# A change to a kernel

A Trainium2 kernel in raw Bass. Each change is traced through the code before it is run; then its result is given, and at the end why.

## The inputs

From the reference program:

~~~python
kernel_name = 'mk_recurrent_d1_jaxref_r8_e7a584'
_drawn_inputs = setup_inputs
def setup_inputs(seed: int=0):
    np.random.seed(seed)
    _w = jnp.asarray
    def _L0_attn_setup():
        import jax, jax.numpy as jnp
        import numpy as np
        DIM = 512
        N_HEADS = 32
        HEAD_DIM = DIM // N_HEADS
        key = jax.random.key(seed)
        k0, k1, k2, k3, k4 = jax.random.split(key, 5)
        B, T = (2, 256)
        x = jax.random.normal(k0, (B, T, DIM), dtype=jnp.float32)
        s = 1.0 / np.sqrt(DIM)
        wq = jax.random.normal(k1, (DIM, DIM), dtype=jnp.float32) * s
        wk = jax.random.normal(k2, (DIM, HEAD_DIM), dtype=jnp.float32) * s
        wv = jax.random.normal(k3, (DIM, HEAD_DIM), dtype=jnp.float32) * s
        wo = jax.random.normal(k4, (DIM, DIM), dtype=jnp.float32) * s
        return {'x': x, 'wq': wq, 'wk': wk, 'wv': wv, 'wo': wo}
    _L0_attn_in = _L0_attn_setup()
    def _L0_ffn_setup():
        import jax, jax.numpy as jnp
        import numpy as np
        THRESHOLD = 3.0
        def _ste_quant_rows(a):
            scale = jnp.max(jnp.abs(a), axis=-1, keepdims=True) / 127.0
            scale = jnp.maximum(scale, 1e-08)
            q = jnp.clip(jnp.round(a / scale), -127.0, 127.0) * scale
            return a + jax.lax.stop_gradient(q - a)
        def _linear8bit(x, W, b):
            col_max = jnp.max(jnp.abs(x), axis=tuple(range(x.ndim - 1)))
            outlier = col_max > THRESHOLD
            x_in = jnp.where(outlier, 0.0, x)
            x_out = jnp.where(outlier, x, 0.0)
            y = _ste_quant_rows(x_in) @ _ste_quant_rows(W).T
            y = y + x_out @ W.T + b
            return y
        key = jax.random.key(seed)
        k1, k2, k3, k4, k5 = jax.random.split(key, 5)
        dim1, dim2 = (512, 2048)
        x = jax.random.normal(k1, (4, 256, dim1), dtype=jnp.float32)
        W1 = jax.random.normal(k2, (dim2, dim1), dtype=jnp.float32) * 0.02
        b1 = jax.random.normal(k3, (dim2,), dtype=jnp.float32) * 0.01
        W2 = jax.random.normal(k4, (dim1, dim2), dtype=jnp.float32) * 0.02
        b2 = jax.random.normal(k5, (dim1,), dtype=jnp.float32) * 0.01
        return {'x': x, 'W1': W1, 'b1': b1, 'W2': W2, 'b2': b2}
    _L0_ffn_in = _L0_ffn_setup()
    _d = {'L0_attn_x': _L0_attn_in['x'], 'L0_attn_wq': _L0_attn_in['wq'], 'L0_attn_wk': _L0_attn_in['wk'], 'L0_attn_wv': _L0_attn_in['wv'], 'L0_attn_wo': _L0_attn_in['wo'], 'L0_ffn_W1': _L0_ffn_in['W1'], 'L0_ffn_b1': _L0_ffn_in['b1'], 'L0_ffn_W2': _L0_ffn_in['W2'], 'L0_ffn_b2': _L0_ffn_in['b2']}
    _x0 = _d['L0_attn_x']
    _d['L0_attn_x'] = jax.random.normal(jax.random.fold_in(jax.random.key(seed), 1), (4, 512, 512), dtype=_x0.dtype)
    del _x0
    return _d
def setup_inputs(seed=0):
    import zlib
    import numpy as np
    out = dict(_drawn_inputs(seed))
    spreads = {}
    factors = {'L0_ffn_b1': 64.0, 'L0_ffn_b2': 62.185}
    for name, (base, spread) in spreads.items():
        noise = np.random.default_rng([zlib.crc32(name.encode()), seed]).standard_normal(out[name].shape)
        drawn = base * np.exp(spread * noise) if base else spread * noise
        out[name] = jnp.asarray(drawn.astype(out[name].dtype))
    for name, factor in factors.items():
        out[name] = (out[name] * factor).astype(out[name].dtype)
    return out
~~~

## The kernel

This version passes the check below. Parts that the changes do not touch are left out, as marked.

~~~python
from contextlib import ExitStack
import concourse.bass as bass
from concourse import mybir
ALU = mybir.AluOpType
ACT = mybir.ActivationFunctionType
AX_X = mybir.AxisListType.X
F32 = mybir.dt.float32
F32R = mybir.dt.float32r
BF16 = mybir.dt.bfloat16
P = 128
BANK = 512
LN_EPS = 1e-5
THRESHOLD = 3.0
QMAX = 127.0
SCALE_MIN = 1e-8
MAGIC = 12582912.0
SPARE, RUN, STEP = 100, 5, 2.0 ** 25
def block_layernorm_attention_ffn(nc, x, wq, wk, wv, wo, W1, b1, W2, b2, out):
    B, T, D = x.shape
# ... lines 20 to 22 left out
    N = B * T
    KT = D // P
    NT = N // P
    QT = T // P
# ... lines 27 to 39 left out
    w1q_d = nc.dram_tensor("w1_rounded_scratch", (2, P, D), F32, kind="Internal").ap()
    w2p_d = nc.dram_tensor("w2_parts_scratch", (FT, 2, P, D), F32, kind="Internal").ap()
    with ExitStack() as whole:
        def sem(name):
            return whole.enter_context(nc.semaphore(name))
        def sb_in(ctx):
            return lambda name, shape, dt=F32: ctx.enter_context(nc.sbuf_tensor(name, shape, dt))
        sb = sb_in(whole)
        ps = whole.enter_context(nc.psum_tensor("ps", [P, 8, BANK], F32))
# ... lines 49 to 52 left out
        big_h = sb("big_h", [P, KT, N], F32R)
        big_l = sb("big_l", [P, KT, N], F32R)
# ... lines 55 to 63 left out
        sa = sb_in(attn_ctx)
# ... lines 65 to 69 left out
        stack = [sa("stack0", [P, NPAIR, T], F32R)]
        later_q = sa("later_q", [P, P])
        def fill_spare(i):
            spare = slice(6 * HD, P)
            return nc.gpsimd.tensor_copy(stack[i][spare, :, :].rearrange("r h (j k) -> r (h j) k", k=P),
                                         later_q[spare, :].rearrange("r (o k) -> r o k", o=1)
                                         .broadcast_to([P - 6 * HD, NPAIR * QT, P]))
# ... lines 77 to 82 stand in the diff
        wql = su("wql", [P, KT, D], F32R)
        xth = [su(f"xth{i}", [P, KT, BANK], F32R) for i in range(2)]
        xtl_1 = su("xtl1", [P, KT, BANK], F32R)
# ... lines 86 to 92 stand in the diff
        wkvh, wkvl = w1h_0, w1l_0
        wq_in = [ob[:, 0, :], ob[:, 1, :], w1t_0[:, :], magic_row[:, :]]
        wo_in = xa[:, 0:KT, :]
        kvf, kvh = ob[:, 0, :], ob[:, 1, :]
        diag = w1t_0[:, 0:KT * P // 2].bitcast(BF16).rearrange("p (c k) -> p c k", k=P)
        bnst = sp_("bnst", [P, NT, 6])
        mv = sp_("mv", [P, NT, 2])
        ve = sp_("ve", [P, NT])
        sd = sp_("sd", [P, NT])
# ... lines 102 to 110 stand in the diff
        X_LOADED = 16
        s_x = [None] + [sem(f"x_loaded{g}") for g in range(1, B)]
        s_wload = {n: sem(f"{n}_loaded") for n in ("wo", "wkv", "b1")}
        s_wq = sem("wq_loaded")
        s_wkvz = sem("wkv_zeroed")
        s_pool = sem("pool_step")
        s_const = sem("constants_ready")
# ... lines 118 to 123 left out
        s_pa = sem("a_bank_full")
        s_pah = sem("a_bank_high_taken")
        s_paf = sem("a_bank_free")
# ... lines 127 to 130 left out
        s_magc = sem("column_magic_ready")
# ... lines 132 to 143 left out
        a_order = [("t", 0, k) for k in range(KT)]
        for g in range(B - 1):
            at = 3 if g + 2 < B else 2
            a_order += [("kv", g, 0)] + [("q", g, k) for k in range(at)]
            a_order += [("t", g + 1, k) for k in range(KT)]
# ... lines 149 to 162 stand in the diff
            return rows[:, :, :].rearrange("p k (o n) -> p k o n", o=1).broadcast_to([P, KT, 6, HD])
        def tiles_of(part):
            if part < 2:
                return slice(QT // 2 * part, QT // 2 * (part + 1))
            return slice(QT * (part - 1), QT * part)
        def rows_of(g):
            return slice(QT * (g % 2), QT * (g % 2 + 1))
        pool_steps = [0]
        def score_keys(pool, g):
            low = slice(4 * HD, 6 * HD)
            pool.wait_ge(s_pah, high_at[("kv", g, 0)] + 1)
            pool_steps[0] += 1
            nc.gpsimd.tensor_tensor(kvh[low, :], kvf[low, :], kvh[low, :], ALU.subtract).then_inc(s_pool, 1)
            pool.wait_ge(s_pool, pool_steps[0])
            for p in range(2):
                pool_steps[0] += 1
                nc.gpsimd.tensor_tensor(km[:, g, p, :], kvh, cols[:, p:p + 1].broadcast_to([P, T]),
                                        ALU.mult).then_inc(s_pool, 1)
            pool.wait_ge(s_pool, pool_steps[0])
            for p in range(2):
                nc.gpsimd.tensor_tensor(ks[:, g, p, :], km[:, g, p, :].bitcast(F32),
                                        cols[:, 2 + p:3 + p].broadcast_to([P, T]), ALU.add).then_inc(s_ks, 1)
# ... lines 185 to 194 left out
        with nc.Block() as block:
            @block.sync
            def _(sp):
# ... lines 198 to 211 left out
                sp.dma_start(b1_in[:, :], b1.rearrange("(f p) -> f p", p=P)).then_inc(s_wload["b1"], 16)
                for g in range(B):
# ... lines 214 to 216 left out
                    if g + 2 <= B:
                        sp.wait_ge(s_xns, 16 * (g + 1))
                        sp.wait_ge(s_pa, a_at[("t", g, KT - 1)] + 1)
# ... lines 220 to 223 left out
                    if g == 1:
                        sp.wait_ge(s_paf, a_at[("q", 0, 0)] + 1)
                        stack_queries(sp, 0)
                sp.wait_ge(s_xns, 16 * B)
            @block.gpsimd
            def _(pool):
                def step(ins):
                    pool_steps[0] += 1
                    ins.then_inc(s_pool, 1)
                    pool.wait_ge(s_pool, pool_steps[0])
# ... lines 234 to 236 left out
                nc.gpsimd.affine_select(out=ident[:, :], in_=ident[:, :], compare_op=ALU.is_equal, fill=0.0,
                                        base=0, pattern=[[-1, P]], channel_multiplier=1).then_inc(s_const, 1)
# ... lines 239 to 253 left out
                nc.gpsimd.memset(vones[:, :, :, :], 1.0).then_inc(s_const, 1)
                nc.gpsimd.memset(ones_b[:, :], 1.0)
                pool.wait_ge(s_const, 1)
                nc.gpsimd.tensor_copy(ident_b[:, :], ident[:, :]).then_inc(s_const, 1)
# ... lines 258 to 271 left out
                for k in range(KT):
                    pool.wait_ge(s_wh, 2 + KT + k + 1)
                    nc.gpsimd.tensor_tensor(wol[:, k, :], wo_in[:, k, :], woh[:, k, :].bitcast(F32),
                                            ALU.subtract).then_inc(s_wl, 1)
                pool.wait_ge(s_wl, 2 + KT + KT)
            IDENT_READY, COLS_READY, ALL_READY = 1, 2, 3
            @block.scalar
            def _(act):
# ... lines 280 to 283 left out
                def normalize(g):
                    act.wait_ge(s_sh, g + 1)
                    for i in range(QT * g, QT * (g + 1) if g else QT // 2):
                        rows = xa[:, i % (2 * QT), :]
                        nc.scalar.activation(rows, rows, ACT.Identity, bias=shift[:, i:i + 1],
                                             scale=rstd[:, i:i + 1]).then_inc(s_xn, 1)
                def high(use, dst):
                    n = a_at[use]
                    act.wait_ge(s_pa, n + 1)
                    nc.scalar.copy(dst, ps[:, n % 8, :]).then_inc(s_pah, 1)
# ... lines 294 to 297 left out
                nc.scalar.copy(keys_of(wkvh), repeated(wk_in)).then_inc(s_wh, 1)
                nc.scalar.copy(wkvh[:, :, 7 * HD:P], wv_in[:, :, :]).then_inc(s_wh, 1)
                act.wait_ge(s_wq, 16 * KT)
                for k in range(KT // 2):
                    nc.scalar.copy(wqh[:, k, :], wq_in[k]).then_inc(s_wh, 1)
                for kind, g, k in a_order:
                    if kind == "t":
# ... lines 305 to 307 left out
                        if g == 0 and k == KT - 1:
                            for w in range(KT // 2, KT):
                                nc.scalar.copy(wqh[:, w, :], wq_in[w]).then_inc(s_wh, 1)
                        if k == KT - 1 and g + 1 < B:
                            deviation(g + 2)
                    if kind == "kv":
                        n = a_at[("kv", g, 0)]
                        act.wait_ge(s_pa, n + 1)
                        act.wait_ge(s_wl, 2 + KT)
                        if g:
                            act.wait_ge(s_pa, a_at[("v", g - 1, 0)] + 1)
                            act.wait_ge(s_ks, 2 * g)
                        nc.scalar.copy(kvf, ps[:, n % 8, :])
                        nc.scalar.copy(kvh.bitcast(F32R), ps[:, n % 8, :]).then_inc(s_pah, 1)
# ... lines 322 to 325 left out
                    if (kind, g, k) in (("t", LAST, KT - 1), ("q", LAST - 1, 2)):
                        act.wait_ge(s_wload["wo"], 16)
                        for w in ((0, 1) if kind == "t" else (2, 3)):
                            nc.scalar.copy(woh[:, w, :], wo_in[:, w, :]).then_inc(s_wh, 1)
            @block.vector
            def _(dve):
                steps = [0]
                def step(ins):
                    steps[0] += 1
                    ins.then_inc(s_dve, 1)
                    dve.wait_ge(s_dve, steps[0])
                def layernorm(part):
# ... lines 338 to 355 left out
                    if part != 1:
                        nc.vector.scalar_tensor_tensor(out=shift[:, r], in0=mv[:, r, 0], scalar=-1.0, in1=rstd[:, r],
                                                       op0=ALU.mult, op1=ALU.mult).then_inc(s_sh, 1)
                    else:
                        dve.wait_ge(s_xn, QT // 2)
                        for i in range(QT // 2, QT):
                            nc.vector.tensor_scalar(xa[:, i, :], xa[:, i, :], mv[:, i, 0:1], rstd[:, i:i + 1],
                                                    ALU.subtract, ALU.mult).then_inc(s_xn, 1)
                def weight_low(dst, src, hi, n):
                    dve.wait_ge(s_wh, n)
                    nc.vector.tensor_tensor(dst, src, hi.bitcast(F32), ALU.subtract).then_inc(s_wl, 1)
                def low(use, dst, hi, freed):
                    n = a_at[use]
                    dve.wait_ge(s_pah, high_at[use] + 1)
                    nc.vector.tensor_tensor(dst, ps[:, n % 8, :], hi.bitcast(F32), ALU.subtract).then_inc(s_paf, freed)
# ... lines 371 to 376 left out
                for kind, g, k in a_order:
                    n = a_at[(kind, g, k)]
                    if kind == "t":
                        dve.wait_ge(s_pah, high_at[("t", g, k)] + 1)
                        if g >= 2:
                            dve.wait_ge(s_qkv, g - 1)
                        nc.vector.tensor_tensor(xtl[g % 2][:, k, :], ps[:, n % 8, :],
                                                xth[g % 2][:, k, :].bitcast(F32), ALU.subtract).then_inc(s_tl, 1)
# ... lines 385 to 387 left out
                        if k == KT - 1:
                            if g + 1 < B:
                                layernorm(g + 2)
                            for j in range(0, KT, 2):
                                first = a_at[("t", g, j)] % 8
                                nc.vector.tensor_reduce(colmax[:, j:j + 2, g], ps[:, first:first + 2, :], AX_X,
                                                        ALU.max, apply_absolute_value=True).then_inc(s_paf, 2)
# ... lines 395 to 397 left out
                    if kind == "v":
                        if g == 0:
                            dve.wait_ge(s_const, COLS_READY)
                        dve.wait_ge(s_pa, n + 1)
                        nc.vector.tensor_copy(vones[:, g, :, 0:HD],
                                              ps[:, n % 8, :].rearrange("p (j c) -> p j c", c=P)[:, :, P - HD:P]
                                              ).then_inc(s_paf, 1)
# ... lines 405 to 419 stand in the diff
                def bank(use):
                    n = a_at[use]
                    if n >= 8:
                        pe.wait_ge(s_paf, n - 7)
                    return ps[:, n % 8, :]
                def three(dst, lh, ll, rh, rl, ready=None, weights=None):
                    for n in range(3 * KT):
                        if n % 3 == 0 and ready is not None:
                            pe.wait_ge(s_tl, ready + n // 3)
                        if n % 3 == 0 and weights is not None:
                            pe.wait_ge(s_wl, weights + n // 3)
                        last = product(pe, dst, n, lh, ll, rh, rl)
                    return last
                for kind, g, k in a_order:
                    xh, xl = xth[g % 2], xtl[g % 2]
                    dst = bank((kind, g, k))
                    if kind == "t":
                        if g == 0:
                            if k:
                                continue
                            for j in range(QT):
                                pe.wait_ge(s_xn, j + 1)
                                for f in range(KT):
                                    last = nc.tensor.transpose(ps[:, f, P * j:P * (j + 1)], xa[:, j, P * f:P * (f + 1)],
                                                               ident[:, :])
                                    if j == QT - 1:
                                        last.then_inc(s_pa, 1)
# ... lines 447 to 452 left out
                        last.then_inc(s_pa, 1)
                    if kind == "kv":
# ... lines 455 to 457 left out
                        three(dst, lambda k: wkvh[:, k, :], lambda k: wkvl[:, k, :],
                              lambda k: xh[:, k, :], lambda k: xl[:, k, :],
                              ready=KT * g + 1).then_inc(s_pa, 1)
                    if kind == "q":
                        c = slice(P * k, P * (k + 1))
                        three(dst, lambda k: wqh[:, k, c], lambda k: wql[:, k, c],
                              lambda k: xh[:, k, :], lambda k: xl[:, k, :],
                              weights=2 + 1 if g == 0 and k == 0 else None).then_inc(s_pa, 1)
                    if kind == "v":
                        pe.wait_ge(s_pah, high_at[("kv", g, 0)] + 1)
# ... lines 468 to 471 left out
                                last.then_inc(s_qkv, 1)
                        last.then_inc(s_pa, 1)
# ... lines 474 to 479 stand in the diff
        probs = [sa(f"probs{p}", [P, NP_]) for p in range(2)]
        stack += [sa(f"stack{i}", [P, NPAIR, T], F32R) for i in (1, 2)]
        P_OFF = [NPAIR * sum(T - P * j for j in range(k)) for k in range(QT)]
        rowmax = sa("rowmax", [P, 2, QT + 2, HPF])
        row_hl = sa("row_hl", [P, 2, QT, 2, HPF])
        ta = sa("ta", [P, T // 32, 32])
        tb = sa("tb", [P, T // 32, 32])
# ... lines 487 to 493 left out
        tail_rows = sa("tail_rows", [P, 2, D])
        w1_rec = sa("w1_rec", [P, 2])
        xs = sa("xs", [P, 3])
        MAXB, STB, PVB, MISCB = (0, 1, 2), (3, 4, 5), 6, 7
        NMAX, NST = len(MAXB), len(STB)
        CH = 24
        FOUR = KT + 2
        PIECES = [[(0, True, 0, 2)], [(1, False, 0, 2), (1, True, 0, 2)], [(2, False, 0, 2)],
# ... lines 502 to 552 left out
        STEPS = CH * (U + 3) + LAG
        PV_AT = {11: (0, 0), 16: (0, 1), 22: (1, 0), 27: (1, 1)}
        NORM_AT = {19: 0, 27: 1, 30: 2, 33: 3}
        SHARE_AT, HIGH_AT, LOW_AT = 30, 34, 33
        XLOAD_AT, XMASK_AT, XSCALE_AT, XROUND_AT, XBACK_AT, XSTORE_AT = -1, 15, 21, 25, 26, 30
# ... lines 558 to 567 stand in the diff
        EVENLY = (3, 7, 12, 16)
        PROJECT_AT = spread_over([(j, EVENLY) for j in range(QT)])
        PROJECT_NEXT_TO_LAST = spread_over([(0, EVENLY), (1, EVENLY), (2, (0, 2, 4, 6)), (2, (8, 10, 12, 14))])
        PROJECT_LAST = {CH + 4 + n: divmod(n, QT)[::-1] for n in range(QT * KT)}
        def scored(g):
            t = g - CH - LAG
            return divmod(t, CH) if 0 <= t < CH * U else (-1, -1)
# ... lines 575 to 580 left out
        def projected(g, after=0):
# ... lines 582 to 597 left out
        def tail_tile(g, after=0):
# ... lines 599 to 601 left out
        for g in range(STEPS):
            if maximized(g, MAX_AT) >= FOUR - 1:
                misc.append(("m", maximized(g, MAX_AT), 0))
            b, j, k = projected(g)
            if b >= 0 and k == 0:
                misc.append(("o", b, j))
        misc_at = {use: n for n, use in enumerate(misc)}
# ... lines 609 to 615 stand in the diff
                ring.append(use)
            if g == CH * FOUR - 1:
                MISC_BEFORE = banks_at[MISCB]
        def ring_free(engine, use):
            if use:
                kind, i = use
# ... lines 622 to 634 left out
        with nc.Block() as block:
            def evict(act, b, j):
# ... lines 637 to 640 left out
                nc.scalar.copy(projected_rows(i), ps[:, bank_of(("o", b, j)), :]).then_inc(s_ob, 1)
            def quantize_x(dve, i, part):
# ... lines 643 to 655 left out
                if part == 3:
                    dve.wait_ge(s_xst, 3 * i + 3)
                    nc.vector.scalar_tensor_tensor(out=xm[:, :], in0=xi[:, :], scalar=xs[:, 0:1],
                                                   in1=magic_row[:, :], op0=ALU.mult,
                                                   op1=ALU.add).then_inc(s_xt, 1)
            @block.sync
            def _(sp):
# ... lines 663 to 670 stand in the diff
                        sp.wait_ge(s_z, u + 1)
                    sp.wait_ge(s_mh, u + 1)
                    sp.dma_start(stack[u % 3][6 * HD:6 * HD + 4, :, :].bitcast(F32),
# ... lines 674 to 717 left out
                sp.wait_ge(s_xes, 16 * NT)
            @block.gpsimd
            def _(pool):
# ... lines 721 to 732 stand in the diff
                        pool.wait_ge(s_pah, high_at[("magic", 0, 0)] + 1)
                    if u >= 0:
                        pool.wait_ge(s_xl, 16 * (u + 1))
                        if u:
                            pool.wait_ge(s_xes, 16 * u)
                        nc.gpsimd.tensor_tensor(xm[:, :], xi[:, :], inlier_row[:, :],
                                                ALU.mult).then_inc(s_xm, 1)
                    u = unit_at(g, XROUND_AT)
                    if u >= 0:
                        pool.wait_ge(s_xt, u + 1)
                        nc.gpsimd.tensor_tensor(xm[:, :], xm[:, :], magic_row[:, :],
                                                ALU.subtract).then_inc(s_xr, 1)
                    if unit_at(g, W1_ROUND_AT) == U - 1:
                        pool.wait_ge(s_w1m, 1)
                        nc.gpsimd.tensor_tensor(w1t_0[:, :], w1t_0[:, :], magic_row[:, :],
                                                ALU.subtract).then_inc(s_w1r, 1)
                    u = unit_at(g, SHARE_AT)
                    if u >= 0:
                        pool.wait_ge(s_d2, 3 * u + 2)
                        for p, t in ((0, ta), (1, tb)):
                            r = rec[:, p, :].rearrange("p (a o) -> p a o", o=1).broadcast_to([P, T // 32, HD])
                            nc.gpsimd.tensor_tensor(ta[:, :, HD * p:HD * (p + 1)], t[:, :, 0:HD], r,
                                                    ALU.mult).then_inc(s_nm, 1)
                    u = unit_at(g, LOW_AT)
                    if u >= 0:
                        pool.wait_ge(s_ah, u + 1)
                        nc.gpsimd.tensor_tensor(attended(big_l, u), tb[:, :, :].rearrange("p a b -> p (a b)"),
                                                attended(big_h, u).bitcast(F32), ALU.subtract).then_inc(s_al, 1)
                    u, s_ = scored(g)
                    p, i = divmod(s_, NB)
                    if u >= 0 and s_ < 2 * NB and i + 1 in KT_END:
                        kt = KT_END.index(i + 1)
                        pool.wait_ge(s_exp, 2 * NB * u + NB * p + KT_END[kt])
                        w = T - P * kt
                        d = probs[p][:, P_OFF[kt]:P_OFF[kt] + NPAIR * w].rearrange(
                            "p (h q) -> p h q", h=NPAIR)[:, :, 0:P]
                        nc.gpsimd.affine_select(out=d, in_=d, compare_op=ALU.is_ge, fill=0.0, base=0,
                                                pattern=[[0, NPAIR], [1, P]],
                                                channel_multiplier=-1).then_inc(s_msk, 1)
# ... lines 772 to 778 stand in the diff
                        nc.scalar.copy(magic_row[:, :], full)
                        nc.scalar.mul(inlier_row[:, :], full, 1.0 / MAGIC).then_inc(s_pah, 1)
                    if kind == "kv":
# ... lines 782 to 796 stand in the diff
                            late_evicted(use)
                    u, s_ = scored(g)
                    if 0 <= u < U and s_ < 2 * NB:
                        n = 2 * NB * u + s_
                        p, i = divmod(s_, NB)
                        kt, h0, nh = BANKS[i]
# ... lines 803 to 809 stand in the diff
                        o = P_OFF[kt] + h0 * w
                        nc.scalar.activation(probs[p][:, o:o + nh * w], ps[:, STB[n % NST], 0:nh * w],
                                             ACT.Exp).then_inc(s_exp, 1)
                    u = unit_at(g, HIGH_AT)
                    if u >= 0:
                        act.wait_ge(s_d2, 3 * (u + 1))
                        nc.scalar.copy(attended(big_h, u),
# ... lines 817 to 821 left out
                    if maximized(g, MAX_AT + 1) >= 0:
# ... lines 823 to 826 left out
                        nc.scalar.copy(mhl[:, :], ps[0:2 * HPF, maxima_bank(u), :]).then_inc(s_mh, 1)
                    if unit_at(g, W1_HIGH_AT) == U - 1:
                        act.wait_ge(s_w1t, 1)
                        nc.scalar.copy(flat[0], ps[:, STB[0], :]).then_inc(s_w1hi, 1)
# ... lines 831 to 834 left out
                    if i >= 0:
                        act.wait_ge(s_tt, i + 1)
                        nc.scalar.copy(big_h[:, :, P * i:P * (i + 1)],
# ... lines 838 to 843 stand in the diff
                    ins.then_inc(s_d2, 1)
                    if wait:
                        dve.wait_ge(s_d2, steps[0])
                def normalize(u, part):
                    if part == 0:
# ... lines 849 to 851 left out
                        nc.vector.transpose(ta[:, :, :].rearrange("p a b -> p (a b)"),
                                            ps[:, PVB, :]).then_inc(s_pvf, 1)
                    if part == 1:
# ... lines 855 to 857 left out
                        nc.vector.transpose(tb[:, :, :].rearrange("p a b -> p (a b)"),
                                            ps[:, PVB, :]).then_inc(s_pvf, 1)
                    if part == 2:
                        dve.wait_ge(s_pvf, 2 * u + 2)
                        step(nc.vector.reciprocal(rec[:, 0, :], ta[:, :, HD]), False)
                        step(nc.vector.reciprocal(rec[:, 1, :], tb[:, :, HD]))
                    if part == 3:
                        dve.wait_ge(s_nm, 2 * (u + 1))
# ... lines 866 to 871 stand in the diff
                        if c == 0 and u >= 2:
                            dve.wait_ge(s_mt, X_LOADED + u - 1)
                        dve.wait_ge(s_max, g + 1)
                        bank, mine = ps[:, ring_at["p", g][0], :], rowmax[:, u % 2, :, :]
                        if m == 3:
                            src = bank.rearrange("p (s a k) -> p s a k", s=2, a=2)
                            dst = mine[:, QT:QT + 2, :].rearrange("p s (a h) -> p s a h", a=2)[:, :, :, hp]
                        else:
                            qt, _, p0, npar = PIECES[m][0]
# ... lines 881 to 883 left out
                        nc.vector.tensor_reduce(dst, src, AX_X, ALU.max).then_inc(s_red, 1)
# ... lines 885 to 895 left out
                    if i >= 0:
                        dve.wait_ge(s_xh, i + 1)
                        nc.vector.tensor_tensor(big_l[:, :, P * i:P * (i + 1)],
                                                ps[:, MAXB[i % NMAX], :].rearrange("p (k t) -> p k t", k=KT),
                                                big_h[:, :, P * i:P * (i + 1)].bitcast(F32),
                                                ALU.subtract).then_inc(s_xlo, 1)
# ... lines 902 to 923 left out
                    if unit_at(g, W1_LOW_AT) == U - 1:
                        dve.wait_ge(s_w1hi, 1)
                        dve.wait_ge(s_sm[(U - 1) % 3], 16 * ((U - 1) // 3 + 1))
                        nc.vector.tensor_tensor(flat[1], ps[:, STB[0], :], flat[0].bitcast(F32),
                                                ALU.subtract).then_inc(s_w1lo, 1)
                    if maximized(g, 0) >= 0:
# ... lines 930 to 935 left out
                        dve.wait_ge(s_rh, u + 1)
                        nc.vector.tensor_tensor(row_hl[:, u % 2, :, 1, :], whole, high, ALU.subtract).then_inc(s_rl, 1)
# ... lines 938 to 945 stand in the diff
                        last.then_inc(s_pa, 1)
                    for use, at in LATE_AT.items():
                        kind, _, k = use
                        dst = ps[:, LATE_BANK[use], :]
                        if kind == "v" and g == at:
                            pe.wait_ge(s_pah, high_at[("kv", LAST, 0)] + 1)
                            for j in range(QT):
                                last = nc.tensor.transpose(dst[:, P * j:P * (j + 1)], kvf[:, P * j:P * (j + 1)],
# ... lines 954 to 961 stand in the diff
                            for n in range(2 * (g - at), 2 * (g - at) + 2):
                                if kind == "kv":
                                    last = product(pe, dst, n, lambda k: wkvh[:, k, :], lambda k: wkvl[:, k, :],
                                                   lambda k: xth[LAST % 2][:, k, :], lambda k: xtl[LAST % 2][:, k, :])
                                else:
                                    last = product(pe, dst, n, lambda k: wqh[:, k, c], lambda k: wql[:, k, c],
                                                   lambda k: xth[LAST % 2][:, k, :], lambda k: xtl[LAST % 2][:, k, :])
                            if g == at + LATE_STEPS - 1:
                                last.then_inc(s_pa, 1)
                def max_piece(u, c):
                    hp, m = divmod(c, 6)
                    n = CH * u + c
                    if c == 0 and u == KT * LAST:
                        pe.wait_ge(s_ks, 2 * B)
                        pe.wait_ge(s_kz, 2 * B)
                    if c == 0 and u < 3:
                        pe.wait_ge(s_z, u + 1)
                    if m == 0:
# ... lines 980 to 985 stand in the diff
                        keys = slice(P * qt, P * qt + P) if own else slice(0, P * qt)
                        w = keys.stop - keys.start
                        if m == 1:
                            dst = bank.rearrange("p (a k) -> p a k", a=2)[:, :, keys]
                        else:
                            dst = bank[:, o:o + npar * w].rearrange("p (a k) -> p a k", a=npar)
# ... lines 992 to 995 left out
                def scores(u, s):
# ... lines 997 to 1002 left out
                    if n == 0:
                        pe.wait_ge(s_pah, high_at[("q", LAST, 2)] + 1)
# ... lines 1005 to 1010 left out
                def pv(u, p, group):
                    if group == 0 and 2 * u + p == 0:
                        pe.wait_ge(s_pah, high_at[("q", LAST, 3)] + 1)
# ... lines 1014 to 1024 left out
                def misc_bank(use):
                    before = [o for o in misc[:misc_at[use]] if bank_of(o) == bank_of(use)]
# ... lines 1027 to 1049 left out
                def maxima(u):
                    pe.wait_ge(s_rl, u + 1)
                    if u < FOUR - 1:
                        bank, before = ring_at["m", u]
# ... lines 1054 to 1062 left out
                for g in range(STEPS):
# ... lines 1064 to 1077 left out
                    if i >= 0:
                        pe.wait_ge(s_tr[i % 2], 16 * (i // 2 + 1))
                        if i < NMAX:
                            pe.wait_ge(s_red, CH * U)
# ... lines 1082 to 1107 left out
        one = ExitStack()
# ... lines 1109 to 1138 left out
        HB, SQ = 4, 32
# ... lines 1140 to 1151 left out
        two = ExitStack()
# ... lines 1153 to 1220 left out
        with nc.Block() as block:
# ... lines 1222 to 1229 left out
            def _(sp):
# ... lines 1231 to 1245 left out
                def load_w1_turned(f):
                    sp.wait_ge(s_w1k[f % 2], X_LOADED + 16 * (f // 2))
                    for b in range(HB):
                        rows = w1q_d[f % 2, :, :].rearrange("(a i) (b n) -> b i a n", a=HB, b=HB)[b]
                        sp.dma_start(w1t[f % 2][SQ * b:SQ * (b + 1), :].rearrange("i (a n) -> i a n", a=HB),
                                     rows).then_inc(s_w1x, 16)
# ... lines 1252 to 1352 left out
            def _(pool):
                nc.gpsimd.memset(absmax[:, :], 0.0).then_inc(s_acc, 1)
                def round_w1(f):
                    pool.wait_ge(s_w1m, f + 1)
                    if f == 1:
                        nc.gpsimd.tensor_tensor(w1t[f % 2][:, :], w1t[f % 2][:, :], magic_row[:, :],
                                                ALU.subtract).then_inc(s_w1r, 1)
                    else:
                        nc.gpsimd.tensor_tensor(w1n[f % 2][:, :].rearrange("p (b k i) -> p k b i", b=HB, k=KT),
                                                w1t[f % 2][:, :].rearrange("p (k b i) -> p k b i", b=HB, k=KT),
                                                magic_row[:, :].rearrange("p (k b i) -> p k b i", b=HB, k=KT),
                                                ALU.subtract).then_inc(s_w1r, 1)
                def low_w1(f):
                    pool.wait_ge(s_w1hi, f + 1)
                    nc.gpsimd.tensor_tensor(w1l[f % 2][:, :, :].rearrange("p k (a j) -> p k a j", a=HB),
                                            w1t[f % 2][:, :].rearrange("p (a k j) -> p k a j", a=HB, k=KT),
                                            w1h[f % 2][:, :, :].rearrange("p k (a j) -> p k a j", a=HB).bitcast(F32),
                                            ALU.subtract).then_inc(s_w1lo, 1)
# ... lines 1371 to 1391 left out
            def _(act):
# ... lines 1393 to 1395 left out
                def high_w2(m):
# ... lines 1397 to 1400 left out
                    nc.scalar.copy(w2h[m % RB], w2f[m % 2]).then_inc(s_v3, 1)
                def high_w1(f):
                    if f == 1:
# ... lines 1404 to 1406 left out
                        rows = ps[:, 4 + n % 4, :]
                    else:
# ... lines 1409 to 1411 left out
                        rows = w1t[f % 2][:, :].rearrange("p (a k j) -> p k a j", a=HB, k=KT)
                    nc.scalar.copy(dst, rows).then_inc(s_w1hi, 1)
# ... lines 1414 to 1448 left out
                nc.scalar.copy(w2_row[:, :], ps[:, 0, :]).then_inc(s_rr, 1)
                def copy_rec(g):
# ... lines 1451 to 1453 left out
                    nc.scalar.copy(rec_row[:, BANK * g:BANK * (g + 1)], ps[:, REC_BANK[g], :]).then_inc(s_rr, 1)
# ... lines 1455 to 1477 left out
            def _(dve):
# ... lines 1479 to 1709 left out
            def _(pe):
# ... lines 1711 to 1844 left out
~~~

## The check

Each version is built for the chip and then run in the instruction-level simulator with its race detector on. The run must end, and the outputs must be finite and agree with the reference within bounds. A version can fail by a data race, a semaphore race, a deadlock, NaN or inf, wrong values, a read of memory that it has not written, or a refusal by the build. The simulator fills memory that was never written with NaN and refuses most reads of bytes that still belong to an earlier tile.

## Change 1, to the kernel above

~~~diff
--- before.py
+++ after.py
@@ -77,6 +77,10 @@
         cols = sa("cols", [P, 4])
         later_k = sa("later_k", [P, P])
         ones_b = sa("ones_b", [P, P], BF16)
+        ident_b = sa("ident_b", [P, P], BF16)
+        colmax = sa("colmax", [P, KT, B])
+        colm = sa("colm", [P, KT])
+        magc = sa("magc", [P, KT])
         until_scored = ExitStack()
         su = sb_in(until_scored)
         wqh = su("wqh", [P, KT, D], F32R)
@@ -86,7 +90,6 @@
         prep = ExitStack()
         sp_ = sb_in(prep)
         xtl = [sp_("xtl0", [P, KT, BANK], F32R), xtl_1]
-        ident_b = sp_("ident_b", [P, P], BF16)
         xa = sp_("xa", [P, 2 * QT, D])
         wk_in = sp_("wk_in", [P, KT, HD])
         wv_in = sp_("wv_in", [P, KT, HD])
@@ -102,9 +105,6 @@
         rstd = sp_("rstd", [P, NT])
         nt_ = sp_("newton", [P, NT])
         shift = sp_("shift", [P, NT])
-        colmax = sp_("colmax", [P, KT, B])
-        colm = sp_("colm", [P, KT])
-        magc = sp_("magc", [P, KT])
         band = sp_("band", [P, 1])
         b1_in = sp_("b1_in", [FT, P])
         s_x0 = [sem(f"x_tile{j}_loaded_then_later_stage") for j in range(QT)]
@@ -149,14 +149,18 @@
             if g + 2 < B:
                 a_order += [("q", g, 3), ("v", g, 0)]
             else:
-                a_order += [("q", g, 2), ("v", g, 0), ("b1", 0, 0), ("q", g, 3)]
+                a_order += [("q", g, 2), ("v", g, 0), ("b1", 0, 0)]
         LAST = B - 1
-        late = [("magic", 0, 0), ("kv", LAST, 0), ("q", LAST, 0), ("q", LAST, 1), ("v", LAST, 0),
+        BRIDGE = ("q", LAST - 1, KT - 1)
+        late = [BRIDGE, ("kv", LAST, 0), ("q", LAST, 0), ("q", LAST, 1), ("v", LAST, 0), ("magic", 0, 0),
                 ("q", LAST, 2), ("q", LAST, 3)]
+        late_queries = [use for use in late if use[0] == "q"]
         a_at = {use: n for n, use in enumerate(a_order + late)}
         high_at = {use: n for n, use in enumerate([u for u in a_order if u[0] in ("t", "kv", "q")] + late)}
-        def late_low_count(k):
-            return len(a_order) + k + 1
+        def late_low_count(n):
+            return len(a_order) + n + 1
+        LATE_BANK = {BRIDGE: 2, ("magic", 0, 0): 5, ("kv", LAST, 0): 6, ("q", LAST, 0): 5, ("q", LAST, 1): 4,
+                     ("v", LAST, 0): 6, ("q", LAST, 2): 3, ("q", LAST, 3): 6}
         def keys_of(weights):
             return weights[:, :, 0:6 * HD].rearrange("p k (c n) -> p k c n", n=HD)
         def repeated(rows):
@@ -405,15 +409,6 @@
                     if kind == "b1":
                         dve.wait_ge(s_pa, n + 1)
                         nc.vector.tensor_copy(b1_col[:, :], ps[:, n % 8, 0:FT]).then_inc(s_paf, 1)
-                        dve.wait_ge(s_const, ALL_READY)
-                        dve.wait_ge(s_paf, a_at[("t", LAST, KT - 1)] + 1)
-                        step(nc.vector.tensor_reduce(colm[:, :], colmax[:, :, :], AX_X, ALU.max))
-                        step(nc.vector.tensor_scalar(magc[:, :], colm[:, :], THRESHOLD, MAGIC, ALU.is_le,
-                                                     ALU.mult))
-                        for c in range(KT):
-                            last = nc.vector.tensor_scalar(diag[:, c, :], ident_b[:, :], magc[:, c:c + 1], None,
-                                                           ALU.mult)
-                        last.then_inc(s_magc, 1)
             @block.tensor
             def _(pe):
                 pe.wait_ge(s_const, IDENT_READY)
@@ -474,6 +469,10 @@
                     if kind == "b1":
                         pe.wait_ge(s_wload["b1"], 16)
                         nc.tensor.transpose(dst[:, 0:FT], b1_in[:, :], ident[0:FT, 0:FT]).then_inc(s_pa, 1)
+                g, c = BRIDGE[1], slice(P * BRIDGE[2], P * (BRIDGE[2] + 1))
+                pe.wait_ge(s_paf, max(n for use, n in a_at.items() if use in a_order and n % 8 == LATE_BANK[BRIDGE]) + 1)
+                three(ps[:, LATE_BANK[BRIDGE], :], lambda k: wqh[:, k, c], lambda k: wql[:, k, c],
+                      lambda k: xth[g % 2][:, k, :], lambda k: xtl[g % 2][:, k, :]).then_inc(s_pa, 1)
         prep.close()
         until_scored.close()
         NP_ = NPAIR * sum(T - P * k for k in range(QT))
@@ -558,10 +557,9 @@
         LATE_AT = {("kv", LAST, 0): 0, ("q", LAST, 0): 6, ("q", LAST, 1): 12, ("v", LAST, 0): 18,
                    ("q", LAST, 2): 18, ("q", LAST, 3): 24}
         LATE_STEPS = 3 * KT // 2
-        LATE_BANK = {("magic", 0, 0): STB[2], ("kv", LAST, 0): PVB, ("q", LAST, 0): STB[2], ("q", LAST, 1): STB[1],
-                     ("v", LAST, 0): PVB, ("q", LAST, 2): STB[0], ("q", LAST, 3): PVB}
-        def late_row(k):
-            return tail_rows[:, k % 2, :]
+        MAGIC_AT = 20
+        def late_row(use):
+            return tail_rows[:, late_queries.index(use) % 2, :]
         T0 = 2 * CH + 4 - LAG
         def spread_over(windows):
             return {T0 + CH * w + at: (j, k) for j, (w, steps) in enumerate(windows) for k, at in enumerate(steps)}
@@ -609,7 +607,7 @@
         ring, ring_at, banks_at = [], {}, {}
         for g in range(CH * U):
             for use in [("p", g)] + ([("m", maximized(g, MAX_AT))] if 0 <= maximized(g, MAX_AT) < FOUR - 1 else []):
-                banks = MAXB + (MISCB,) if g < CH * FOUR else MAXB
+                banks = MAXB[:2] + (MISCB, MAXB[2]) if g < CH * FOUR else MAXB
                 bank = banks[len(ring) % len(banks)]
                 ring_at[use] = (bank, banks_at.get(bank))
                 banks_at[bank] = use
@@ -663,8 +661,8 @@
                 def queries(u):
                     if u >= 3:
                         sp.wait_ge(s_st, 2 * NB * (u - 2))
-                    if u >= KT * LAST:
-                        sp.wait_ge(s_paf, late_low_count(KT - 1))
+                    if u >= KT * LAST - 1:
+                        sp.wait_ge(s_paf, late_low_count(len(late_queries) - 1))
                     stack_queries(sp, u)
                 def maxima(u):
                     if u < 3:
@@ -721,12 +719,17 @@
                 for i in (1, 2):
                     fill_spare(i).then_inc(s_z, 1)
                     pool.wait_ge(s_z, i + 1)
+                def late_low(use):
+                    _, b, k = use
+                    pool.wait_ge(s_pah, high_at[use] + 1)
+                    rows = slice(T * b, T * (b + 1))
+                    nc.gpsimd.tensor_tensor(big_l[:, k, rows], late_row(use), big_h[:, k, rows].bitcast(F32),
+                                            ALU.subtract).then_inc(s_paf, 1)
+                late_low(BRIDGE)
+                pool.wait_ge(s_paf, late_low_count(0))
                 score_keys(pool, LAST)
                 for k in range(KT):
-                    pool.wait_ge(s_pah, high_at[("q", LAST, k)] + 1)
-                    rows = slice(T * LAST, T * (LAST + 1))
-                    nc.gpsimd.tensor_tensor(big_l[:, k, rows], late_row(k), big_h[:, k, rows].bitcast(F32),
-                                            ALU.subtract).then_inc(s_paf, 1)
+                    late_low(("q", LAST, k))
                 for g in range(STEPS):
                     u = unit_at(g, XMASK_AT)
                     if u == 0:
@@ -772,7 +775,7 @@
             @block.scalar
             def _(act):
                 def late_evicted(use):
-                    kind, _, k = use
+                    kind, b, k = use
                     act.wait_ge(s_pa, a_at[use] + 1)
                     full = ps[:, LATE_BANK[use], :]
                     if kind == "magic":
@@ -782,15 +785,17 @@
                         nc.scalar.copy(kvf, full)
                         nc.scalar.copy(kvh.bitcast(F32R), full).then_inc(s_pah, 1)
                     if kind == "q":
-                        if k >= 2:
-                            act.wait_ge(s_paf, late_low_count(k - 2))
-                        nc.scalar.copy(late_row(k), full)
-                        nc.scalar.copy(big_h[:, k, T * LAST:T * (LAST + 1)], full).then_inc(s_pah, 1)
+                        if late_queries.index(use) >= 2:
+                            act.wait_ge(s_paf, late_low_count(late_queries.index(use) - 2))
+                        nc.scalar.copy(late_row(use), full)
+                        nc.scalar.copy(big_h[:, k, T * b:T * (b + 1)], full).then_inc(s_pah, 1)
                     if kind == "v":
                         nc.scalar.copy(vones[:, LAST, :, 0:HD],
                                        full.rearrange("p (j c) -> p j c", c=P)[:, :, P - HD:P]).then_inc(s_pah, 1)
                 for g in range(STEPS):
-                    if g == 1:
+                    if g == 0:
+                        late_evicted(BRIDGE)
+                    if g == MAGIC_AT + 1:
                         late_evicted(("magic", 0, 0))
                     for use, at in LATE_AT.items():
                         if g == at + (1 if use[0] == "v" else LATE_STEPS):
@@ -803,7 +808,7 @@
                         w = T - P * kt
                         if n == NB:
                             act.wait_ge(s_kz, 2 * B)
-                            act.wait_ge(s_paf, late_low_count(KT - 1))
+                            act.wait_ge(s_paf, late_low_count(len(late_queries) - 1))
                         act.wait_ge(s_st, n + 1)
                         if u:
                             act.wait_ge(s_pv, pv_count(u - 1, p, group_of(kt)))
@@ -838,6 +843,18 @@
                                        ps[:, MAXB[i % NMAX], :].rearrange("p (k t) -> p k t", k=KT)).then_inc(s_xh, 1)
             @block.vector
             def _(dve):
+                def column_magic():
+                    dve.wait_ge(s_const, ALL_READY)
+                    dve.wait_ge(s_paf, a_at[("t", LAST, KT - 1)] + 1)
+                    nc.vector.tensor_reduce(colm[:, :], colmax[:, :, :], AX_X, ALU.max).then_inc(s_magc, 1)
+                    dve.wait_ge(s_magc, 1)
+                    nc.vector.tensor_scalar(magc[:, :], colm[:, :], THRESHOLD, MAGIC, ALU.is_le,
+                                            ALU.mult).then_inc(s_magc, 1)
+                    dve.wait_ge(s_magc, 2)
+                    for c in range(KT):
+                        last = nc.vector.tensor_scalar(diag[:, c, :], ident_b[:, :], magc[:, c:c + 1], None,
+                                                       ALU.mult)
+                    last.then_inc(s_magc, 1)
                 steps = [0]
                 def step(ins, wait=True):
                     steps[0] += 1
@@ -866,6 +883,8 @@
                         step(nc.vector.transpose(tb[:, :, :].rearrange("p a b -> p (a b)"),
                                                  ta[:, :, :].rearrange("p a b -> p (a b)")), False)
                 for g in range(STEPS):
+                    if g == MAGIC_AT - 8:
+                        column_magic()
                     if g < CH * U:
                         u, c = divmod(g, CH)
                         hp, m = divmod(c, 6)
@@ -938,8 +957,9 @@
             @block.tensor
             def _(pe):
                 def late_products(g):
-                    if g == 0:
-                        pe.wait_ge(s_magc, 1)
+                    if g == MAGIC_AT:
+                        pe.wait_ge(s_magc, 3)
+                        pe.wait_ge(s_pah, high_at[("q", LAST, 0)] + 1)
                         for c in range(KT):
                             last = nc.tensor.matmul(ps[:, LATE_BANK["magic", 0, 0], P * c:P * (c + 1)], ones_b[:, :],
                                                     diag[:, c, :], start=True, stop=True)
@@ -954,8 +974,6 @@
                                                            ident[:, :])
                             last.then_inc(s_pa, 1)
                         if kind in ("kv", "q") and at <= g < at + LATE_STEPS:
-                            if use == ("q", LAST, 0) and g == at:
-                                pe.wait_ge(s_pah, high_at[("magic", 0, 0)] + 1)
                             if use == ("q", LAST, 3) and g == at:
                                 pe.wait_ge(s_pah, high_at[("v", LAST, 0)] + 1)
                             c = slice(P * k, P * (k + 1))
@@ -980,6 +998,8 @@
                         pe.wait_ge(s_sq[u % 3][hp], 16 * 3 * (u // 3 + 1))
                     bank, before = ring_at["p", n]
                     ring_free(pe, before)
+                    if before is None and bank == LATE_BANK[BRIDGE]:
+                        pe.wait_ge(s_pah, high_at[BRIDGE] + 1)
                     bank, o = ps[:, bank, :], 0
                     for qt, own, p0, npar in PIECES[m]:
                         rows = slice(0, P if own else 6 * HD)
~~~

### Trace

**Step 1. The hunks.** The setup gives B=4, T=512, D=512, so KT=4, QT=4, LAST=3.
- `ident_b`, `colmax`, `colm` and `magc` move from `sp_` to `sa`: 256+64+16+16 = 352 bytes that now live through the second block.
- `a_order` loses ("q",2,3), which becomes `BRIDGE`, first in `late`. "magic" moves behind "v". `LATE_BANK` moves up with literal banks, and `late_low_count` takes a place in `late_queries`.
- DVE in block 1 loses the `colm`/`magc`/`diag` work. PE in block 1 gains the BRIDGE products at its end, into bank 2.
- `late_row` is indexed by place in `late_queries`. The ring order becomes 0,1,7,2 in the early phase.
- SP waits from u=11 on. Pool subtracts BRIDGE first. ACT evicts BRIDGE at g=0 and magic at g=21.
- DVE runs `column_magic` at g=12, with `s_magc` reaching 3. PE makes magic at g=20, and q0 loses its wait. `max_piece` gains a wait for bank 2.

**Step 2. Names and bytes of the moved tensors.** `ident_b` is written by Pool in block 1 (`tensor_copy(ident_b...)`). `colmax` is written by the DVE reduces in block 1. `colm` and `magc` are written in `column_magic` before they are read. All four are in `sa`, so no tensor of the second block is put over them. Block 1 holds the same bytes as before; block 2 holds 352 more. The total cannot be formed from the printed lines.

The `sa` tensors precede `until_scored`, so the later overlay of `probs` and `stack1/2` on `until_scored` and `prep` moves as a whole. Relative positions stay as they were.

**Step 3. Numbers of a_order.** t0: 0-3. kv0 and q0-2: 4-7. t1: 8-11. q3: 12, v: 13. kv1: 14, q: 15-17, t2: 18-21, q3: 22, v1: 23. kv2: 24, q: 25-26, t3: 27-30, q2: 31, v2: 32, b1: 33. BRIDGE is 34, and 34 % 8 = 2, the literal bank.

Its wait takes the largest n with n % 8 = 2, which is 26, so `s_paf >= 27`; `bank()` would give n-7 = 27, the same. Use 26 is q(2,1), released by the DVE `low` after ACT's high copy, so both readers of bank 2 are done.

**Step 4. Operands of BRIDGE.** g=2 selects `xth[0]` and `xtl[0]`. Is their data still g=2's? Only t4 would overwrite it, and B=4 has none; t3 writes index 1. PE passed `ready=KT*2+1` and onward in kv2, so the low parts are present. The `wql` waits were met at q(0,0). The lambdas use `c` and `g` at once, inside `three`.

**Step 5. The overlay after block 1.** `xtl0` is in `prep`, which closes, and `stack1` may lie on it. Pool's `fill_spare(1)` starts block 2. Nothing inside block 1 waits for BRIDGE's `s_pa` any more; can the fill overtake those matmuls? Only the end of `nc.Block()` stands between them, and its lines are not printed. The earlier text leaned on the same boundary: DVE's last reads of `ident_b` and `magc`, both in `prep`, had no wait in block 1. The Trainium skill's PSUM page says that a drain waits for the engine to go fully idle; whether the block end issues one is not shown. This stays a residual risk.

**Step 6. Order on s_pa and s_pah.** PE in block 2 ends kv at g=5, q0 at 11, q1 at 17, v at 18, magic at 20, q2 at 23, q3 at 29, with BRIDGE before them. ACT evicts BRIDGE at 0, kv at 6, q0 at 12, q1 at 18, v at 19, magic at 21, q2 at 24, q3 at 30. Both follow `late` exactly: BRIDGE, kv, q0, q1, v, magic, q2, q3. Every indexed wait names the right increment.

**Step 7. s_paf.** The old `len(a_order)` was 35, the new one is 34. Block 1 lost one DVE release, assuming the unseen q branch gives one as its bank arithmetic requires. Pool's BRIDGE low makes 35 = `late_low_count(0)`, then q0..q3 give 36..39. `late_low_count(4)` = 39 is what SP (u>=11) and ACT (n==NB) wait for. BRIDGE is unit 4*2+3 = 11, so SP's bound `KT * LAST - 1` covers it.

**Step 8. tail_rows slots.** BRIDGE uses row 0, q0 row 1, q1 row 0, q2 row 1, q3 row 0. q1 waits for 35 (BRIDGE read), q2 for 36 (q0 read), q3 for 37 (q1 read). Pool waits on `s_pah` of the second ACT copy; the skill's PSUM page calls the ScalarE queue strict FIFO, so the row copy precedes it. Pool reads SBUF only, which is legal for it.

**Step 9. Bank 2 in block 2.** The first ring entries take 0, 1, 7, 2. At g=3 `before` is None and the bank is 2, so PE waits for `high_at[BRIDGE] + 1`, given by ACT at g=0 with no dependence on PE's pieces. Bank 7 was last use 31, released in block 1.

At g=144 the ring narrows to three banks. If five maxima have entered, entry 149 takes bank 2 after entry 147, two back; entry 150 already takes bank 0 after 148, two back. `ring_free` follows the recorded user, and `MISC_BEFORE` comes from the same table. The exact m positions are not printed.

**Step 10. Bank 5.** q0 writes it at g=6..11 with no wait; its last block 1 use is 29 (t3), whose reduce released it. Magic at g=20 waits for `high_at[("q", LAST, 0)] + 1`. Scores reach bank 5 only after n==0 waits for q2's high, number 6 in `late`, past magic's number 5. Bank 6 passes kv, v, q3 through the waits on kv's and v's highs. Banks 4 and 3 take q1 and q2 fresh.

**Step 11. column_magic.** `s_const >= 3` and `s_paf >= 31` hold from block 1. The reduce gives 1, the threshold op waits for 1 and gives 2, the `diag` ops wait for 2, and the last gives 3. PE waits for 3, and by the DVE's own waits for 1 and 2 the skill's warning about stale same-engine scalars is heeded. `diag` lies in `w1t_0`, whose block 1 readers were ACT's wq copy and DVE's `weight_low` and whose later printed users in block 2 are the `U - 1` W1 steps.

Could DVE at g=12 wait on PE at g=20? It needs `s_max` 12 only, from PE steps 0 to 11, so there is no cycle.

**Step 12. Late magic.** Pool's first mask waits for magic's high, and Pool passes q3's low (ACT g=30) before its loop in any case. The later `magic_row` readers follow the mask through `s_xm`/`s_xt`. Nothing printed reads `magic_row` or `inlier_row` between g=1 and g=21.

**Step 13. Weighing.** No count, slot or bank disagrees. The residual risks are the block boundary over `xtl0`, 352 bytes of space, and unseen lines. The riskiest new access is the ring's write to bank 2 at g=3 over BRIDGE, closed by `pe.wait_ge(s_pah, high_at[BRIDGE] + 1)`. The forecast is a pass.

Verdict before the run: it passes the check (chance of passing: 77 in 100).

### Result

The version passed the check. It also gave the right result on a Trainium2 chip.

## Why change 1 passed

A near version failed with a data race:

~~~text
RaceCondition: Serialization hazard (Pool instruction with Q7 core 4 reading SBUF partitions 64-79 then Pool instruction with Q7 core 0 reading SBUF partitions 64-79): the earlier instruction is Pool instruction #98 and engine Pool is only synchronized with Pool instructions through #97 when the current instruction issues; two Q7 cores both reading, or both writing, the same 16 SBUF partitions at the same time can corrupt data and hang the Pool engine (seen on trn2 hardware). Make the Pool engine wait for the earlier instruction's completion before it issues the current one.
Earlier instruction:
[cut]
~~~

From that version to this one:

~~~diff
--- before.py
+++ after.py
@@ -727,4 +727,5 @@
                                             ALU.subtract).then_inc(s_paf, 1)
                 late_low(BRIDGE)
+                pool.wait_ge(s_paf, late_low_count(0))
                 score_keys(pool, LAST)
                 for k in range(KT):
~~~

The easiest break is on Pool. `late_low(BRIDGE)` works on all partitions from 0, so core 4 reads 64-79. The next compute instruction, the first in `score_keys`, uses `low = slice(4 * HD, 6 * HD)`; HD is 16, so it starts at partition 64 and core 0 reads 64-79.

The wait on `s_pah` inside `score_keys` counts ACT's copies and says nothing about Pool's subtraction. `pool.wait_ge(s_paf, late_low_count(0))` does: the count is 34+0+1 = 35, the increment that `late_low(BRIDGE)` gives on completion.

The near version lacks only that line, and its message names core 4 then core 0 on partitions 64-79. Its #98 is the BRIDGE subtraction: between the wait after the last `fill_spare` and `score_keys`, no other Pool compute instruction is issued.

The deciding rule comes from the message: two cores both reading, or both writing, the same 16 partitions need a completion wait between them. The GPSIMD page states the related stale-read case and that consecutive Pool instructions are no barrier.

In the earlier kernel `score_keys` followed `fill_spare`, and `pool.wait_ge(s_z, i + 1)` stood between them. The `late_low` calls for q1, q2 and q3 follow full-partition instructions, so the cores keep their partitions.

The bank 2 wait on `high_at[BRIDGE] + 1` also holds.

The trace in hindsight. Forecast right, but the main risk was never tested. Step 7 computes "Pool's BRIDGE low makes 35 = `late_low_count(0)`" and does not link it to Pool's own wait or to the start at partition 64. Step 13's "The riskiest new access is the ring's write to bank 2" misplaces the risk: the near run failed at the Pool pair. The bank, slot and semaphore counts recount correctly. Step 2's "Relative positions stay as they were" is false inside `prep`: `ident_b` was declared between `xtl0` and `xa`, so by declaration order `xa` and the tensors after it lie at least 256 bytes nearer to `xtl0` than before; no fault came of it.

Step 5 rested on the unprinted block end, step 2 on an unformed space total, step 7 on an unseen q branch, step 9 on unprinted maxima positions; step 8 inferred completion from strict FIFO. The build settles space; the clean simulator and chip runs leave no fault seen in the others.

To carry over. When a Pool instruction is inserted ahead of one whose operands start at a different partition, map both to cores from their own start partitions and look for a Pool wait on the earlier one's completion.
